# Reordering the start of each gated-attention block, the gated output product, the attention residual add and the activation table load

A Trainium2 kernel in raw Bass, reviewed for correctness before it was run.

## The reference

~~~python
import numpy as np
import jax
import jax.numpy as jnp
def _softmax(x, axis=-1):
    return jax.nn.softmax(x, axis=axis)
def _gelu(x):
    return jax.nn.gelu(x, approximate=True)
def _silu(x):
    return jax.nn.silu(x)
def _sigmoid(x):
    return jax.nn.sigmoid(x)
def _layernorm(x, axis=-1, eps=1e-05):
    m = jnp.mean(x, axis=axis, keepdims=True)
    v = jnp.var(x, axis=axis, keepdims=True)
    return (x - m) / jnp.sqrt(v + eps)
def _scatter_add(tgt, idx, src, axis=0):
    return tgt.at[idx].add(src)
def _segment_sum(src, seg, n):
    return jax.ops.segment_sum(src, seg, n)
kernel_name = 'mk_decoder_postln_d1_seqx_r8_1aae87'
def setup_inputs(seed: int=0):
    np.random.seed(seed)
    _w = jnp.asarray
    def _rec_inputs():
        import jax
        import jax.numpy as jnp
        _rk = jax.random.key(seed)
        x = -0.0002928 + 1 * jax.random.normal(jax.random.fold_in(_rk, 1), (1, 1024, 128), jnp.float32)
        _lenS = 1024 - jax.random.randint(jax.random.fold_in(_rk, 7), (1,), 0, max(1, 1024 // 4) + 1, jnp.int32)
        _lenS2 = 6404 - jax.random.randint(jax.random.fold_in(_rk, 8), (1,), 0, max(1, 6404 // 4) + 1, jnp.int32)
        _ctx_1024P = jax.random.normal(jax.random.fold_in(_rk, 11), (1, 16, 128), jnp.float32)
        _ctx_1024c = jax.random.dirichlet(jax.random.fold_in(_rk, 511), 0.3 * jnp.ones((16,), jnp.float32), (1, 6404))
        _ctx_1024t = jnp.einsum('bsk,bkd->bsd', _ctx_1024c, _ctx_1024P)
        _ctx_1024t = _ctx_1024t * jax.lax.rsqrt(jnp.mean(jnp.square(_ctx_1024t)) + 1e-12) * 0.953939
        ctx_1024 = -1.39393e-06 + 0.999914 * (_ctx_1024t + 0.3 * jax.random.normal(jax.random.fold_in(_rk, 611), (1, 6404, 128), jnp.float32))
        _validS = jnp.arange(1024)[None, :] < _lenS[:, None]
        _validS2 = jnp.arange(6404)[None, :] < _lenS2[:, None]
        _causal = jnp.tril(jnp.ones((1024, 1024), dtype=bool))
        mask_Bx1x1xS2_fk0 = jnp.where(jnp.broadcast_to(_validS2[:, None, None, :], (1, 1, 1, 6404)), 0.0, 1.0).astype(jnp.float32)
        return (x, ctx_1024, mask_Bx1x1xS2_fk0)
    x, ctx_1024, mask_Bx1x1xS2_fk0 = _rec_inputs()
    def _L0_attn_setup():
        import jax, jax.numpy as jnp
        import numpy as np
        D_MODEL = 128
        N_HEADS = 4
        KEY_DIM = 128
        VALUE_DIM = 256
        DK = KEY_DIM // N_HEADS
        DV = VALUE_DIM // N_HEADS
        LOW_RANK = 16
        GATE_NORM = 16.0
        EPS = 1e-05
        def _gla_scan(q, k, v, gk):
            B, H, L, dk = q.shape
            dv = v.shape[-1]
            qs = jnp.moveaxis(q, 2, 0)
            ks_ = jnp.moveaxis(k, 2, 0)
            vs = jnp.moveaxis(v, 2, 0)
            gs = jnp.moveaxis(gk, 2, 0)
            def step(S, inp):
                q_t, k_t, v_t, g_t = inp
                S = S * jnp.exp(g_t)[..., None] + k_t[..., None] * v_t[..., None, :]
                o_t = jnp.einsum('bhk,bhkv->bhv', q_t, S)
                return (S, o_t)
            S0 = jnp.zeros((B, H, dk, dv), q.dtype)
            _, os = jax.lax.scan(step, S0, (qs, ks_, vs, gs))
            return jnp.moveaxis(os, 0, 2)
        key = jax.random.key(seed)
        ks = jax.random.split(key, 10)
        B, L = (2, 256)
        gain = 2.0 ** (-2.5)
        def xavier(k, shape, g=gain):
            fan_in, fan_out = (shape[0], shape[1])
            a = g * np.sqrt(6.0 / (fan_in + fan_out))
            return jax.random.uniform(k, shape, jnp.float32, -a, a)
        return {'x': jax.random.normal(ks[0], (B, L, D_MODEL), jnp.float32), 'Wq': xavier(ks[1], (D_MODEL, KEY_DIM)), 'Wk': xavier(ks[2], (D_MODEL, KEY_DIM)), 'Wv': xavier(ks[3], (D_MODEL, VALUE_DIM)), 'Wg': xavier(ks[4], (D_MODEL, VALUE_DIM)), 'gk_w1': xavier(ks[5], (D_MODEL, LOW_RANK)), 'gk_w2': xavier(ks[6], (LOW_RANK, KEY_DIM)), 'gk_b2': jnp.zeros((KEY_DIM,), jnp.float32), 'g_norm_w': jnp.ones((DV,), jnp.float32), 'Wo': xavier(ks[7], (VALUE_DIM, D_MODEL))}
    _L0_attn_all = _L0_attn_setup()
    _L0_attn_in = {k: v for k, v in _L0_attn_all.items() if k in ('Wq', 'Wk', 'Wv', 'Wg', 'gk_w1', 'gk_w2', 'gk_b2', 'g_norm_w', 'Wo')}
    del _L0_attn_all
    def _L0_xattn_setup():
        import jax, jax.numpy as jnp
        import numpy as np
        B, S, D, H = (2, 256, 128, 16)
        DH = D // H
        def _split_heads(x):
            b, s, _ = x.shape
            return x.reshape(b, s, H, DH).transpose(0, 2, 1, 3)
        key = jax.random.key(seed)
        ks = jax.random.split(key, 8)
        scale = 0.02
        return {'query': jax.random.normal(ks[0], (B, S, D), jnp.float32), 'key': jax.random.normal(ks[1], (B, S, D), jnp.float32), 'value': jax.random.normal(ks[2], (B, S, D), jnp.float32), 'mask': jax.random.randint(ks[3], (B, 1, 1, S), 0, 2).astype(jnp.float32), 'Wq': jax.random.normal(ks[4], (D, D), jnp.float32) * scale, 'bq': jnp.zeros((D,), jnp.float32), 'Wk': jax.random.normal(ks[5], (D, D), jnp.float32) * scale, 'bk': jnp.zeros((D,), jnp.float32), 'Wv': jax.random.normal(ks[6], (D, D), jnp.float32) * scale, 'bv': jnp.zeros((D,), jnp.float32), 'Wo': jax.random.normal(ks[7], (D, D), jnp.float32) * scale, 'bo': jnp.zeros((D,), jnp.float32)}
    _L0_xattn_all = _L0_xattn_setup()
    _L0_xattn_in = {k: v for k, v in _L0_xattn_all.items() if k in ('Wq', 'bq', 'Wk', 'bk', 'Wv', 'bv', 'Wo', 'bo')}
    del _L0_xattn_all
    def _L0_ffn_setup():
        import jax, jax.numpy as jnp
        import numpy as np
        B, S, D, H, E, K = (2, 128, 128, 64, 16, 4)
        HS = 2 * H
        def silu(z):
            return z * jax.nn.sigmoid(z)
        key = jax.random.key(seed)
        ks = jax.random.split(key, 8)
        sc = lambda fan_in: 1.0 / np.sqrt(fan_in)
        x = jax.random.normal(ks[0], (B, S, D), jnp.float32)
        gate_w = jax.random.normal(ks[1], (E, D), jnp.float32) * sc(D)
        ws_in = jax.random.normal(ks[2], (D, HS), jnp.float32) * sc(D)
        vs_in = jax.random.normal(ks[3], (D, HS), jnp.float32) * sc(D)
        ws_out = jax.random.normal(ks[4], (HS, D), jnp.float32) * sc(HS)
        e_win = jax.random.normal(ks[5], (E, D, H), jnp.float32) * sc(D)
        e_vin = jax.random.normal(ks[6], (E, D, H), jnp.float32) * sc(D)
        e_wout = jax.random.normal(ks[7], (E, H, D), jnp.float32) * sc(H)
        return {'x': x, 'gate_w': gate_w, 'ws_in': ws_in, 'vs_in': vs_in, 'ws_out': ws_out, 'e_win': e_win, 'e_vin': e_vin, 'e_wout': e_wout}
    _L0_ffn_all = _L0_ffn_setup()
    _L0_ffn_in = {k: v for k, v in _L0_ffn_all.items() if k in ('gate_w', 'ws_in', 'vs_in', 'ws_out', 'e_win', 'e_vin', 'e_wout')}
    del _L0_ffn_all
    return {'x': x, 'ctx_1024': ctx_1024, 'mask_Bx1x1xS2_fk0': mask_Bx1x1xS2_fk0, 'L0_attn_Wq': _L0_attn_in['Wq'], 'L0_attn_Wk': _L0_attn_in['Wk'], 'L0_attn_Wv': _L0_attn_in['Wv'], 'L0_attn_Wg': _L0_attn_in['Wg'], 'L0_attn_gk_w1': _L0_attn_in['gk_w1'], 'L0_attn_gk_w2': _L0_attn_in['gk_w2'], 'L0_attn_gk_b2': _L0_attn_in['gk_b2'], 'L0_attn_g_norm_w': _L0_attn_in['g_norm_w'], 'L0_attn_Wo': _L0_attn_in['Wo'], 'L0_xattn_Wq': _L0_xattn_in['Wq'], 'L0_xattn_bq': _L0_xattn_in['bq'], 'L0_xattn_Wk': _L0_xattn_in['Wk'], 'L0_xattn_bk': _L0_xattn_in['bk'], 'L0_xattn_Wv': _L0_xattn_in['Wv'], 'L0_xattn_bv': _L0_xattn_in['bv'], 'L0_xattn_Wo': _L0_xattn_in['Wo'], 'L0_xattn_bo': _L0_xattn_in['bo'], 'L0_ffn_gate_w': _L0_ffn_in['gate_w'], 'L0_ffn_ws_in': _L0_ffn_in['ws_in'], 'L0_ffn_vs_in': _L0_ffn_in['vs_in'], 'L0_ffn_ws_out': _L0_ffn_in['ws_out'], 'L0_ffn_e_win': _L0_ffn_in['e_win'], 'L0_ffn_e_vin': _L0_ffn_in['e_vin'], 'L0_ffn_e_wout': _L0_ffn_in['e_wout']}
def reference(x, ctx_1024, mask_Bx1x1xS2_fk0, L0_attn_Wq, L0_attn_Wk, L0_attn_Wv, L0_attn_Wg, L0_attn_gk_w1, L0_attn_gk_w2, L0_attn_gk_b2, L0_attn_g_norm_w, L0_attn_Wo, L0_xattn_Wq, L0_xattn_bq, L0_xattn_Wk, L0_xattn_bk, L0_xattn_Wv, L0_xattn_bv, L0_xattn_Wo, L0_xattn_bo, L0_ffn_gate_w, L0_ffn_ws_in, L0_ffn_vs_in, L0_ffn_ws_out, L0_ffn_e_win, L0_ffn_e_vin, L0_ffn_e_wout):
    import jax
    import jax.numpy as jnp
    def _L0_attn_ref(x, Wq, Wk, Wv, Wg, gk_w1, gk_w2, gk_b2, g_norm_w, Wo):
        import jax, jax.numpy as jnp
        import numpy as np
        D_MODEL = 128
        N_HEADS = 4
        KEY_DIM = 128
        VALUE_DIM = 256
        DK = KEY_DIM // N_HEADS
        DV = VALUE_DIM // N_HEADS
        LOW_RANK = 16
        GATE_NORM = 16.0
        EPS = 1e-05
        def _gla_scan(q, k, v, gk):
            B, H, L, dk = q.shape
            dv = v.shape[-1]
            qs = jnp.moveaxis(q, 2, 0)
            ks_ = jnp.moveaxis(k, 2, 0)
            vs = jnp.moveaxis(v, 2, 0)
            gs = jnp.moveaxis(gk, 2, 0)
            def step(S, inp):
                q_t, k_t, v_t, g_t = inp
                S = S * jnp.exp(g_t)[..., None] + k_t[..., None] * v_t[..., None, :]
                o_t = jnp.einsum('bhk,bhkv->bhv', q_t, S)
                return (S, o_t)
            S0 = jnp.zeros((B, H, dk, dv), q.dtype)
            _, os = jax.lax.scan(step, S0, (qs, ks_, vs, gs))
            return jnp.moveaxis(os, 0, 2)
        B, L, _ = x.shape
        scale = DK ** (-0.5)
        def heads(t, d):
            return t.reshape(B, L, N_HEADS, d).transpose(0, 2, 1, 3)
        q = heads(x @ Wq, DK) * scale
        k = heads(x @ Wk, DK)
        v = heads(x @ Wv, DV)
        gk = heads(jax.nn.log_sigmoid(x @ gk_w1 @ gk_w2 + gk_b2) / GATE_NORM, DK)
        o = _gla_scan(q, k, v, gk)
        o = o.transpose(0, 2, 1, 3)
        g = (x @ Wg).reshape(B, L, N_HEADS, DV)
        rms = o * jax.lax.rsqrt(jnp.mean(o * o, axis=-1, keepdims=True) + EPS)
        o = rms * g_norm_w * (g * jax.nn.sigmoid(g))
        o = o.reshape(B, L, VALUE_DIM)
        return o @ Wo
    def _L0_xattn_ref(query, key, value, mask, Wq, bq, Wk, bk, Wv, bv, Wo, bo):
        import jax, jax.numpy as jnp
        import numpy as np
        B, S, D, H = (2, 256, 128, 16)
        DH = D // H
        def _split_heads(x):
            b, s, _ = x.shape
            return x.reshape(b, s, H, DH).transpose(0, 2, 1, 3)
        q = _split_heads(query @ Wq + bq)
        k = _split_heads(key @ Wk + bk)
        v = _split_heads(value @ Wv + bv)
        logits = jnp.einsum('bhqd,bhkd->bhqk', q, k) / jnp.sqrt(jnp.float32(DH))
        logits = logits + mask * -1000000000.0
        attn = jax.nn.softmax(logits, axis=-1)
        out = jnp.einsum('bhqk,bhkd->bhqd', attn, v)
        out = out.transpose(0, 2, 1, 3).reshape(query.shape[0], -1, D)
        return out @ Wo + bo
    def _L0_ffn_ref(x, gate_w, ws_in, vs_in, ws_out, e_win, e_vin, e_wout):
        import jax, jax.numpy as jnp
        import numpy as np
        B, S, D, H, E, K = (2, 128, 128, 64, 16, 4)
        HS = 2 * H
        def silu(z):
            return z * jax.nn.sigmoid(z)
        b, s, d = x.shape
        T = b * s
        xf = x.reshape(T, d)
        g = jax.nn.sigmoid(xf @ gate_w.T)
        topv, topi = jax.lax.top_k(g, K)
        wn = topv / jnp.sum(topv, axis=-1, keepdims=True)
        combine = jnp.zeros_like(g).at[jnp.arange(T)[:, None], topi].add(wn)
        hin = jnp.einsum('td,edh->eth', xf, e_win)
        vin = jnp.einsum('td,edh->eth', xf, e_vin)
        h = silu(hin) * vin * combine.T[:, :, None]
        routed = jnp.einsum('eth,ehd->td', h, e_wout)
        shared = silu(xf @ ws_in) * (xf @ vs_in) @ ws_out
        return (shared + routed).reshape(b, s, d)
    x = _layernorm(x + _L0_attn_ref(x, L0_attn_Wq, L0_attn_Wk, L0_attn_Wv, L0_attn_Wg, L0_attn_gk_w1, L0_attn_gk_w2, L0_attn_gk_b2, L0_attn_g_norm_w, L0_attn_Wo), axis=-1)
    x = _layernorm(x + _L0_xattn_ref(x, ctx_1024, ctx_1024, mask_Bx1x1xS2_fk0, L0_xattn_Wq, L0_xattn_bq, L0_xattn_Wk, L0_xattn_bk, L0_xattn_Wv, L0_xattn_bv, L0_xattn_Wo, L0_xattn_bo), axis=-1)
    x = _layernorm(x + _L0_ffn_ref(x, L0_ffn_gate_w, L0_ffn_ws_in, L0_ffn_vs_in, L0_ffn_ws_out, L0_ffn_e_win, L0_ffn_e_vin, L0_ffn_e_wout), axis=-1)
    return x
_drawn_inputs = setup_inputs
def setup_inputs(seed=0):
    import zlib
    import numpy as np
    out = dict(_drawn_inputs(seed))
    spreads = {'L0_attn_gk_b2': (0.0, 2.0),
     'L0_attn_g_norm_w': (1.0, 0.6),
     'L0_xattn_bq': (0.0, 0.8),
     'L0_xattn_bk': (0.0, 2.0),
     'L0_xattn_bv': (0.0, 0.1),
     'L0_xattn_bo': (0.0, 0.1)}
    factors = {'L0_attn_gk_w1': 57.667, 'L0_attn_gk_w2': 89.948, 'L0_xattn_Wq': 8.0, 'L0_xattn_Wk': 8.0}
    for name, (base, spread) in spreads.items():
        noise = np.random.default_rng([zlib.crc32(name.encode()), seed]).standard_normal(out[name].shape)
        drawn = base * np.exp(spread * noise) if base else spread * noise
        out[name] = jnp.asarray(drawn.astype(out[name].dtype))
    for name, factor in factors.items():
        out[name] = (out[name] * factor).astype(out[name].dtype)
    return out
~~~

## The kernel before

This version passed the check below.

Parts that the change does not touch are left out, as marked.

~~~python
from contextlib import ExitStack
import concourse.bass as bass
from concourse import mybir
F32 = mybir.dt.float32
BF16 = mybir.dt.bfloat16
U16 = mybir.dt.uint16
ACT = mybir.ActivationFunctionType
ALU = mybir.AluOpType
AX = mybir.AxisListType
P = 128
T = 1024
D = 128
NB, TB = 2, 512
NC = TB // P
GH, DK, DV = 4, 32, 64
LEVELS = 7
SKV = 6404
KT = -(-SKV // P)
SP = KT * P
XH, DH = 16, 8
NHG, HG = 4, 4
GT = 3
NG = KT // GT
STEPS = 4
UNITS = NB * NHG
SPLIT = 48
HALF = 64
ROW_MASK, ROW_SPLIT, ROW_MAX = 0, 3, 51
E, EH, TOPK = 16, 64, 4
NPS = E // 2 + 1
EPS = 1e-5
KC = GT * P
BOUND_MAX = 60.0
K_PART = (0, 0, 0, 1, 1, 2)
Q_PART = (0, 1, 2, 0, 1, 0)
LOAD = 16 * 2 * 6
KP = 3
def build(nc, A, out):
    with ExitStack() as ctx:
        def sb(name, shape, dt=F32):
            return ctx.enter_context(nc.sbuf_tensor(name, shape, dt))
        def sem(name):
            return ctx.enter_context(nc.semaphore(name))
        def dram(name, shape, dt):
            return nc.dram_tensor(name, shape, dt, kind="Internal").ap()
        def rep(ap, axis, n):
            dims = [list(d) for d in ap.ap]
            return bass.AP(ap.tensor, ap.offset, dims[:axis] + [[0, n]] + dims[axis:])
        ps = ctx.enter_context(nc.psum_tensor("ps", [P, 8, 512], F32))
# ... lines 50 to 166 left out
        S = {}
# ... lines 168 to 171 left out
        CTX = ((0, 3), (3, 7), (7, 12), (12, NG))
# ... lines 173 to 194 left out
        LAST = SKV - (KT - 1) * P
        block = ctx.enter_context(nc.Block())
        @block.sync
        def _(sp):
            def load(key):
                for dst, src in loads[key]:
                    sp.dma_start(dst, src).then_inc(s("in_" + key), 16)
            load("xw")
            def load_context(i):
                dst, src = loads["ctx"][i]
                sp.dma_start(dst, src).then_inc(s(f"in_ctx{i}"), 16)
            load_context(0)
            sp.dma_start(wvalid, A["mask"][0:3 * KC].partition_broadcast(P)).then_inc(s("in_wv"), 16)
# ... lines 208 to 302 left out
        def _(pool):
# ... lines 304 to 320 left out
            link(pool.memset(minus_half[:, :], -0.5))
            def rsqrt(n, width):
                pool.wait_ge(s("rs_in"), n)
                pool.tensor_tensor(rs[:, 1, 0:width], rs[:, 0, 0:width], minus_half[:, :].broadcast_to([P, width]),
                                   ALU.pow).then_inc(s("rs_out"), 1)
            for b in range(NB):
                if b == 0:
# ... lines 328 to 332 left out
                for lv in range(LEVELS):
# ... lines 334 to 337 left out
                    link(pool.tensor_tensor(sv[:, :, 0, :], sv[:, :, 0, :],
                                            rep(pv[:, :, 1, m - 1], 2, m), ALU.add))
                    pool.tensor_tensor(pv[:, :, 1, :], pv[:, :, 1, :],
                                       rep(pv[:, :, 0, m - 1], 2, m), ALU.add).then_inc(s("lvl_upd"), 1)
                    pool.wait_ge(s("lvl_upd"), b * LEVELS + lv + 1)
                pool.wait_ge(s("vg_free"), b + 1)
                gw4 = gw.rearrange("p c (h v) -> p (c h) v", v=DV)
                pool.tensor_tensor(gw4, gw4, rep(gnw[:, :], 1, NC * GH), ALU.mult).then_inc(s("gw"), 1)
                rsqrt(2 * b + 1, GH * NC)
                rsqrt(2 * b + 2, NC)
            pool.wait_ge(s("v_aug"), NG)
            pool.wait_ge(s("v_zero"), 1)
# ... lines 350 to 358 left out
            for n in range(2 * NB):
                rsqrt(2 * NB + n + 1, NC)
        @block.scalar
        def _(act):
# ... lines 363 to 366 left out
                ins.then_inc(s("act_order"), 1)
                act.wait_ge(s("act_order"), order[0])
            act.wait_ge(s("centre"), 1)
            for c in range(NG):
                act.wait_ge(s("k_ps"), c + 1)
                if c >= 2:
                    act.wait_ge(s("k_rest"), c - 1)
                    act.wait_ge(s("kn_ps"), c - 1)
                act.activation(kf[:, c % 2, :], ps[:, c % 3, 0:KC], ACT.Identity, bias=kbias[:, 0:1])\
                   .then_inc(s("k_f"), 1)
                act.activation(ksq[:, c % 2, :], ps[:, c % 3, 0:KC], ACT.Square, bias=kbias[:, 0:1])\
                   .then_inc(s("k_sq"), 1)
            act.wait_ge(s("k_parts"), NG)
            act.wait_ge(s("in_gw"), 16 * len(loads["gw"]))
            for b in range(NB):
                act.wait_ge(s("qk_ps"), b + 1)
                act.activation(q_t[:, :], ps[:, 0, :], ACT.Copy, scale=float(DK) ** -0.5)\
                   .then_inc(s("q_sb"), 1)
                act.wait_ge(s("z_ps"), b + 1)
                link(act.activation(z1[:, :], ps[:, 3, :], ACT.Abs, bias=b2[:, 0:1]))
                act.sem_inc(s("abs_sb"), 1)
                link(act.activation(z2[:, :], z1[:, :], ACT.Exp, scale=-1.0))
                act.activation(z1[:, :], z2[:, :], ACT.Ln, bias=1.0).then_inc(s("log_sb"), 1)
                def decays(lv):
                    m = 1 << lv
                    pv = pre[:, :].rearrange("p (n two m) -> p n two m", two=2, m=m)
                    sv = suf[:, :].rearrange("p (n two m) -> p n two m", two=2, m=m)
                    if lv == 0:
                        act.wait_ge(s("gate"), b + 1)
                    else:
                        act.wait_ge(s("lvl_upd"), b * LEVELS + lv)
                    if b * LEVELS + lv >= 2:
                        act.wait_ge(s("lvl_kq"), b * LEVELS + lv - 1)
                    e1 = ek[:, lv % 2, :].rearrange("p (n m) -> p n m", m=m)
                    e2 = eq[:, lv % 2, :].rearrange("p (n m) -> p n m", m=m)
                    act.activation(e1, sv[:, :, 0, :], ACT.Exp, scale=1.0 / 16)
                    act.activation(e2, pv[:, :, 1, :], ACT.Exp, scale=1.0 / 16).then_inc(s("lvl_exp"), 1)
                def spread(lv):
                    n = b * LEVELS + lv
                    act.wait_ge(s("lvl_kq"), n + 1)
                    if n >= 2:
                        act.wait_ge(s("lvl_ps"), n - 1)
                    for h in range(GH):
                        r = slice(DK * h, DK * h + DK)
                        ins = act.activation(qx[r, lv % 2, h, :], q_l[r, lv % 2, :], ACT.Copy)
                    ins.then_inc(s("lvl_qx"), 1)
                decays(0)
                decays(1)
                act.wait_ge(s("qx_zero"), b + 1)
                spread(0)
                act.wait_ge(s("vg_ps"), b + 1)
                if b:
                    act.wait_ge(s("og"), b)
                act.activation(gw, ps[:, 4:8, 256:512], ACT.Tanh, scale=0.5)
                act.activation(v_g, ps[:, 4:8, 0:256], ACT.Copy).then_inc(s("v_sb"), 1)
                for lv in range(2, LEVELS):
                    decays(lv)
                    spread(lv - 1)
                act.wait_ge(s("lvl_upd"), (b + 1) * LEVELS)
                act.activation(z1[:, :], suf[:, :], ACT.Exp, scale=1.0 / 16)
                act.activation(z2[:, :], pre[:, :], ACT.Exp, scale=1.0 / 16)
                act.activation(dec[:, :], pre[:, P - 1:TB:P], ACT.Exp, scale=1.0 / 16)\
                   .then_inc(s("fin_exp"), 1)
                spread(LEVELS - 1)
                act.wait_ge(s("o_ps"), b + 1)
                act.activation(sq, ps[:, 4:8, 0:256], ACT.Square).then_inc(s("o_sq"), 1)
                act.wait_ge(s("ogT_ps"), b + 1)
                act.activation(ogT, ps[:, 0:2, :], ACT.Copy).then_inc(s("ogT_sb"), 1)
                act.wait_ge(s("x1T_ps"), b + 1)
                act.activation(x1T[:, :], ps[:, 3, :], ACT.Copy).then_inc(s("x1T_sb"), 1)
                act.wait_ge(s("bound_sq"), b + 1)
                link(act.activation(bound[:, :], bound[:, :], ACT.Ln))
                act.activation(bound[:, :], bound[:, :], ACT.Exp, scale=0.5).then_inc(s("bound"), 1)
            act.sem_inc(s("s_free"), 2)
            act.wait_ge(s("x1T_sb"), NB)
            with act.Fori(0, UNITS * NG) as g:
                for a in range(STEPS):
                    act.wait_ge(s("scores"), g * STEPS + (a + 1))
                    if a < GT:
                        act.wait_ge(s("p_free"), g * GT + (a + 1))
                    act.activation(prob[:, a, :, :], ps[:, 3 * (a % 2):3 * (a % 2) + 3, :], ACT.Exp)\
                       .then_inc(s("s_free"), 1)
            for b in range(NB):
                act.wait_ge(s("x2T_ps"), b + 1)
                act.activation(x2T[:, b, :], ps[:, 2 + b, :], ACT.Copy).then_inc(s("x2T_sb"), 1)
            for b in range(NB):
                act.wait_ge(s("rt_ps"), b + 1)
                act.activation(rt[:, 1, NC * b:NC * b + NC, :], ps[:, 4 + b, 0:NC * E].rearrange("p (c e) -> p c e", e=E),
                               ACT.Exp, scale=-1.0).then_inc(s("rt_exp"), 1)
            for b in range(NB):
                for p in range(NPS):
                    n = b * NPS + p
                    act.wait_ge(s("h_ps"), n + 1)
                    if n >= 2:
                        act.wait_ge(s("hid"), n - 1)
                    act.activation(hsig[:, n % 2, :], ps[:, 1 + 3 * (n % 2), :], ACT.Tanh, scale=0.5)\
                       .then_inc(s("h_tanh"), 1)
        @block.vector
        def _(dve):
# ... lines 466 to 485 left out
            link(dve.tensor_scalar(wvalid[:, :], wvalid[:, :], 0.0, None, ALU.is_equal))
            link(dve.tensor_reduce(csum[:, 3:4], wvalid[:, :], AX.X, ALU.add))
            for c in range(3):
                dve.wait_ge(s("k_ps"), c + 1)
                link(dve.scalar_tensor_tensor(cjunk[:, :], ps[:, c, 0:KC], xb[:, 1:2], wvalid[:, KC * c:KC * c + KC],
                                              ALU.add, ALU.mult, accum_out=csum[:, c:c + 1]))
            link(dve.tensor_reduce(csum[:, 4:5], csum[:, 0:3], AX.X, ALU.add))
            link(dve.tensor_scalar(viol[:, 0:1], csum[:, 3:4], 1.0, 0.0, ALU.is_ge, ALU.is_equal))
            link(dve.tensor_scalar(csum[:, 3:4], csum[:, 3:4], 1.0, None, ALU.max))
            link(dve.reciprocal(csum[:, 3:4], csum[:, 3:4]))
            link(dve.tensor_tensor(csum[:, 4:5], csum[:, 4:5], csum[:, 3:4], ALU.mult))
            dve.tensor_tensor(kbias[:, :], xb[:, 1:2], csum[:, 4:5], ALU.subtract).then_inc(s("centre"), 1)
            dve.wait_ge(s("in_mask"), 32)
            link(dve.tensor_reduce(mkmin[:, :], mk[:, 0, :], AX.X, ALU.min))
            link(dve.tensor_scalar(viol[0:KT, 1:2], mkmin[:, :], 0.0, 0.0, ALU.is_ge, ALU.is_equal))
            link(dve.tensor_scalar(mk[:, 1, :], mk[:, 0, :], -1e9, None, ALU.mult))
            link(dve.tensor_copy(mkp[:, 0, :], mk[:, 1, :]))
            link(dve.tensor_tensor(mk[:, 0, :], mk[:, 1, :], mkp[:, 0, :], ALU.subtract))
# ... lines 504 to 506 left out
            for c in range(NG + 1):
# ... lines 508 to 514 left out
                    dve.tensor_copy(kp[:, (c - 1) % KP, 1, :], kr[:, (c - 1) % 2, :]).then_inc(s("k_mid"), 1)
                if c < NG:
                    dve.wait_ge(s("v_ps"), c + 1)
                    dve.tensor_tensor(vaug[:, GT * c:GT * c + GT, :, :],
                                      ps[:, 3 + c % 2, 0:GT * P].rearrange("p (a h d) -> p a h d", a=GT, h=XH),
                                      rep(bv[:, :], 1, GT).rearrange("p a (h d) -> p a h d", h=XH), ALU.add)\
                       .then_inc(s("v_aug"), 1)
                if c:
                    dve.wait_ge(s("kn_ps"), c)
                    dve.tensor_reduce(dist[:, c - 1:c], ps[0:XH, 5 + (c - 1) % 2, 0:KC], AX.X, ALU.max)\
                       .then_inc(s("kn_max"), 1)
            dve.wait_ge(s("k_parts"), NG)
            dve.wait_ge(s("kn_max"), NG)
            link(dve.tensor_reduce(dist[:, NG:NG + 1], dist[:, 0:NG], AX.X, ALU.max))
            link(dve.tensor_scalar(dist[:, NG:NG + 1], dist[:, NG:NG + 1], 1.02, None, ALU.mult))
            def rsqrt(src, scale, n, idx):
                dve.tensor_scalar(rs[:, 0, 0:n], src, scale, EPS, ALU.mult, ALU.add).then_inc(s("rs_in"), 1)
                dve.wait_ge(s("rs_out"), idx)
            def norm_stats():
                for c in range(NC - 1):
                    dve.bn_stats(st6[:, c, :], ln_r[:, c, :])
                link(dve.bn_stats(st6[:, NC - 1, :], ln_r[:, NC - 1, :]))
            def norm_root():
                for c in range(NC - 1):
                    dve.bn_aggr(mv[:, c, :], st6[:, c, :])
                link(dve.bn_aggr(mv[:, NC - 1, :], st6[:, NC - 1, :]))
                dve.tensor_scalar(rs[:, 0, 0:NC], mv[:, :, 1], 1.0, EPS, ALU.mult, ALU.add).then_inc(s("rs_in"), 1)
            def norm_apply(b, idx, done):
                dve.wait_ge(s("rs_out"), idx)
                for c in range(NC):
                    ins = dve.tensor_scalar(x1[:, NC * b + c, :], ln_r[:, c, :], mv[:, c, 0:1], rs[:, 1, c:c + 1],
                                            ALU.subtract, ALU.mult)
                link(ins)
                dve.sem_inc(s(done), 1)
            def layer_norm(b, idx, done):
                norm_stats()
                norm_root()
                norm_apply(b, idx, done)
            dve.wait_ge(s("in_gw"), 16 * len(loads["gw"]))
            dve.wait_ge(s("in_cst"), 16 * len(loads["cst"]))
            link(dve.tensor_scalar(gnw[:, :], gnw[:, :], 0.5, None, ALU.mult))
            dve.wait_ge(s("in_x"), 16 * len(loads["x"]))
            for b in range(NB):
                dve.wait_ge(s("low_ps"), b + 1)
                link(dve.tensor_copy(low[:, :], ps[0:16, 2, :]))
                dve.sem_inc(s("low_sb"), 1)
                dve.wait_ge(s("qk_ps"), b + 1)
                dve.tensor_copy(k_t[:, :], ps[:, 1, :]).then_inc(s("k_sb"), 1)
                link(dve.memset(suf[:, :], 0.0))
                dve.wait_ge(s("abs_sb"), b + 1)
                link(dve.tensor_scalar(zm[:, :], ps[:, 3, :], b2[:, 0:1], 0.0, ALU.add, ALU.min))
                dve.wait_ge(s("log_sb"), b + 1)
                dve.tensor_tensor(pre[:, :], zm[:, :], z1[:, :], ALU.subtract).then_inc(s("gate"), 1)
                def decayed(lv):
                    m = 1 << lv
                    n = b * LEVELS + lv
                    dve.wait_ge(s("lvl_exp"), n + 1)
                    if n >= 2:
                        dve.wait_ge(s("lvl_ps"), n - 1)
                    two = lambda t: t.rearrange("p (n two m) -> p n two m", two=2, m=m)
                    one = lambda t: t.rearrange("p (n m) -> p n m", m=m)
                    dve.tensor_tensor(two(k_l[:, lv % 2, :])[:, :, 0, :], two(k_t[:, :])[:, :, 0, :],
                                      one(ek[:, lv % 2, :]), ALU.mult)
                    dve.tensor_tensor(one(q_l[:, lv % 2, :]), two(q_t[:, :])[:, :, 1, :],
                                      one(eq[:, lv % 2, :]), ALU.mult).then_inc(s("lvl_kq"), 1)
                def select(lv):
                    m = 1 << lv
                    dve.wait_ge(s("lvl_ps"), b * LEVELS + lv + 1)
                    bank = 2 * (lv % 2)
                    tgt = a_sc.rearrange("p k (n two m) -> p k n two m", two=2, m=m)[:, :, :, 1, :]
                    src = ps[:, bank:bank + 2, :].rearrange("p b (k n m) -> p (b k) n m", n=P // 2 // m, m=m)
                    msk = rep(lmask[:, lv, 0:P // 2].bitcast(U16), 1, NC * GH)\
                        .rearrange("p k (n m) -> p k n m", m=m)
                    link(dve.copy_predicated(tgt, msk, src))
                    dve.sem_inc(s("a_sel"), 1)
                decayed(0)
                dve.wait_ge(s("diag_ps"), b + 1)
                link(dve.tensor_tensor(a_sc.rearrange("p (c h) t -> p h c t", c=NC),
                                       ps[:, 0:4, :].rearrange("p h (c t) -> p h c t", c=NC),
                                       rep(rep(eye[:, :], 1, NC), 1, GH), ALU.mult))
                dve.sem_inc(s("a_diag"), 1)
                decayed(1)
                for lv in range(LEVELS):
# ... lines 598 to 600 left out
                    if lv == 0:
                        dve.wait_ge(s("v_sb"), b + 1)
                        dve.scalar_tensor_tensor(gw, gw, 1.0, ps[:, 4:8, 256:512], ALU.add, ALU.mult)\
                           .then_inc(s("vg_free"), 1)
                dve.wait_ge(s("fin_exp"), b + 1)
                dve.tensor_tensor(kd, k_t[:, :], z1[:, :], ALU.mult)
                dve.tensor_tensor(qd, q_t[:, :], z2[:, :], ALU.mult).then_inc(s("qkd"), 1)
                dve.wait_ge(s("ktok_ps"), b + 1)
                dve.tensor_copy(ktok[:, :, :], ps[:, 0, :].rearrange("p (c n) -> p c n", c=NC))\
                   .then_inc(s("ktok_sb"), 1)
                dve.wait_ge(s("kv_ps"), b + 1)
                link(dve.tensor_tensor(kvtmp, ps[:, 1:3, :].rearrange("p b (c n) -> p (b c) n", c=2),
                                       rep(bdmask[:, :], 1, NC), ALU.mult))
                for c in range(NC):
                    link(dve.scalar_tensor_tensor(state[:, NC * b + c + 1, :], state[:, NC * b + c, :],
                                                  dec[:, c:c + 1], kvtmp[:, c, :], ALU.mult, ALU.add))
                    dve.sem_inc(s("state_ready"), 1)
                dve.wait_ge(s("o_sq"), b + 1)
                link(dve.tensor_reduce(ssq[:, :], sq.rearrange("p c (h v) -> p (c h) v", v=DV), AX.X, ALU.add))
                rsqrt(ssq[:, :], 1.0 / DV, GH * NC, 2 * b + 1)
                r16 = rep(rs[:, 1, 0:GH * NC], 2, DV).rearrange("p (c h) v -> p c h v", c=NC)
                link(dve.tensor_tensor(og.rearrange("p c (h v) -> p c h v", v=DV),
                                       ps[:, 4:8, 0:256].rearrange("p c (h v) -> p c h v", v=DV), r16, ALU.mult))
                dve.wait_ge(s("gw"), b + 1)
                link(dve.tensor_tensor(og, og, gw, ALU.mult))
                dve.sem_inc(s("og"), 1)
                dve.wait_ge(s("wo_ps"), b + 1)
                link(dve.tensor_tensor(ln_r[:, :, :], ps[:, 2, :].rearrange("p (c d) -> p c d", c=NC),
                                       xtok[:, NC * b:NC * b + NC, :], ALU.add))
                layer_norm(b, 2 * b + 2, "x1_ready")
                dve.wait_ge(s("q2_ps"), b + 1)
                if b:
                    dve.wait_ge(s("q_out"), 16 * b)
                link(dve.tensor_scalar(z1[:, :], ps[:, 0, :], xb[:, 0:1], float(DH) ** -0.5, ALU.add, ALU.mult))
                split3(lambda i: qp[:, i, :], z1[:, :], z2[:, :], "q_parts")
                link(dve.tensor_tensor(qsq[:, :], z1[:, :], z1[:, :], ALU.mult))
                dve.sem_inc(s("q_sq"), 1)
                dve.wait_ge(s("qn_ps"), b + 1)
                dve.tensor_scalar(bound[:, :], ps[0:XH, 2, :], dist[:, NG:NG + 1], 1e-20, ALU.mult, ALU.add)\
                   .then_inc(s("bound_sq"), 1)
                dve.wait_ge(s("bound"), b + 1)
                if b == 0:
                    for i in range(KP):
                        dve.wait_ge(s(f"k_out{i}"), 16 * len(range(i, NG, KP)))
                link(dve.tensor_reduce(bmax[:, :], bound[:, :], AX.X, ALU.max))
                link(dve.tensor_scalar(viol[0:XH, 2 + b:3 + b], bmax[:, :], BOUND_MAX, 0.0, ALU.is_le, ALU.is_equal))
                if b == NB - 1:
                    dve.sem_inc(s("viol"), 1)
                    dve.wait_ge(s("viol_ps"), 1)
                    link(dve.tensor_reduce(vsum[:, :], ps[0:1, 1, 0:4], AX.X, ALU.add))
                    dve.tensor_scalar(flag[:, :], vsum[:, :], 0.0, None, ALU.is_gt).then_inc(s("flag"), 1)
                link(dve.tensor_scalar(mneg[:, b, :], bound[:, :], -1.0, -BOUND_MAX, ALU.mult, ALU.max))
                if b:
                    dve.wait_ge(s("m_out"), 16 * b)
                split3(lambda i: mp[:, i, :], mneg[:, b, :], mneg[:, 2, :], "m_parts")
            dve.sem_inc(s("slot1_free"), 1)
            dve.wait_ge(s("flag"), 1)
            general = dve.value_load(flag[0:1, 0:1], min_val=0, max_val=1)
            with dve.If(general > 0):
                dve.sem_inc(s("m_red"), 2)
                with dve.Fori(0, UNITS) as u:
                    with dve.Fori(0, HG * NC) as r:
# ... lines 663 to 679 left out
                for b in range(NB):
                    dve.wait_ge(s("mT_ps"), b + 1)
                    g_link(dve.tensor_tensor(mneg[:, b, :], mneg[:, b, :], ps[0:XH, 0, :], ALU.subtract))
                    dve.sem_inc(s("mT_free"), 1)
                    if b:
                        dve.wait_ge(s("g_m_out"), 16 * b)
                    split3(lambda i: mp[:, i, :], mneg[:, b, :], mneg[:, 2, :], "g_m_parts", g_link)
                dve.wait_ge(s("g_m_out"), 16 * NB)
            dve.sem_inc(s("o_free"), 1)
            dve.sem_inc(s("o_norm"), 1)
            dve.wait_ge(s("m_out"), 16 * NB)
            def normalise(u):
                dve.wait_ge(s("p_free"), u * KT + (KT + GT))
                dve.tensor_copy(osb[:, bass.ds(u, 1), :], ps[:, 6, :]).then_inc(s("o_free"), 1)
                dve.wait_ge(s("den_ps"), u + 1)
                dve.reciprocal(rden[:, :], ps[:, 7, :]).then_inc(s("rden"), 1)
                dve.wait_ge(s("rden"), u + 1)
                dve.wait_ge(s("o_free"), u + 2)
                dve.tensor_tensor(osb[:, bass.ds(u, 1), :], osb[:, bass.ds(u, 1), :], rep(rden, 1, 1), ALU.mult)\
                   .then_inc(s("o_norm"), 1)
            with dve.Fori(0, UNITS - 1) as u:
                normalise(u)
            dve.wait_ge(s("k_slot_free"), UNITS - 1)
            dve.memset(wox[:, :, :], 0.0).then_inc(s("wox_zero"), 1)
            def add_attention(b):
                dve.wait_ge(s("xo_ps"), b + 1)
                link(dve.tensor_tensor(ln_r[:, :, :], ps[:, 7 - 6 * b, :].rearrange("p (c d) -> p c d", c=NC),
                                       x1[:, NC * b:NC * b + NC, :], ALU.add))
                link(dve.tensor_tensor(ln_r[:, :, :], ln_r[:, :, :], rep(bo[:, :], 1, NC), ALU.add))
                layer_norm(b, 2 * NB + b + 1, "x2_ready")
            dve.wait_ge(s("in_late"), 16 * len(loads["late"]))
            add_attention(0)
            normalise(UNITS - 1)
            add_attention(1)
            for b in range(NB):
                dve.wait_ge(s("rt_exp"), b + 1)
                dve.tensor_copy(rt[:, 0, NC * b:NC * b + NC, :],
                                ps[:, 4 + b, 0:NC * E].rearrange("p (c e) -> p c e", e=E)).then_inc(s("rt_sb"), 1)
            dve.wait_ge(s("rt_sb"), NB)
            for c in range(NB * NC - 1):
                dve.max(top[:, c, :], rt[:, 0, c, :])
            link(dve.max(top[:, NB * NC - 1, :], rt[:, 0, NB * NC - 1, :]))
            link(dve.memset(top[:, :, TOPK:8], 3e38))
            for c in range(NB * NC - 1):
                dve.match_replace(rt[:, 2, c, :], top[:, c, :], rt[:, 0, c, :], -3e38)
            link(dve.match_replace(rt[:, 2, NB * NC - 1, :], top[:, NB * NC - 1, :], rt[:, 0, NB * NC - 1, :], -3e38))
            link(dve.tensor_scalar(rt[:, 1, :, :], rt[:, 1, :, :], 1.0, None, ALU.add))
            link(dve.reciprocal(rt[:, 1, :, :], rt[:, 1, :, :]))
            link(dve.scalar_tensor_tensor(rt[:, 1, :, :], rt[:, 2, :, :], -3e38, rt[:, 1, :, :], ALU.is_equal, ALU.mult))
            link(dve.tensor_reduce(wsum[:, 0, :], rt[:, 1, :, :], AX.X, ALU.add))
            link(dve.reciprocal(wsum[:, 1, :], wsum[:, 0, :]))
            link(dve.tensor_tensor(rt[:, 1, :, :], rt[:, 1, :, :], rep(wsum[:, 1, :], 2, E), ALU.mult))
            link(dve.tensor_copy(cb, rt[:, 1, :, :]))
            link(dve.tensor_copy(comb[:, :, 0:E], cb))
# ... lines 734 to 736 left out
            link(dve.tensor_tensor(comb[:, :, 2 * E:3 * E], rt[:, 2, :, :], comb[:, :, E:2 * E], ALU.subtract))
            dve.sem_inc(s("comb"), 1)
            for b in range(NB):
                dve.wait_ge(s("cT_ps"), b + 1)
                dve.tensor_copy(combT[:, b, :], ps[0:3 * E, 7 * b, :]).then_inc(s("combT"), 1)
            def add_experts(b):
                dve.wait_ge(s("y_mm"), (b + 1) * NPS)
                link(dve.tensor_tensor(ln_r[:, :, :], ps[:, 7 * (1 - b), :].rearrange("p (c d) -> p c d", c=NC),
                                       x1[:, NC * b:NC * b + NC, :], ALU.add))
            for b in range(NB):
                for p in range(NPS):
# ... lines 748 to 755 left out
                    h = hsig[:, n % 2, :]
                    link(dve.scalar_tensor_tensor(h, h, 1.0, ps[:, bank, :], ALU.add, ALU.mult))
                    if p:
                        link(dve.tensor_tensor(h, h, ps[:, bank + 2, :], ALU.mult))
                    link(dve.scalar_tensor_tensor(hid[:, n % 2, :], h, 0.5, ps[:, bank + 1, :], ALU.mult, ALU.mult))
                    dve.sem_inc(s("hid"), 1)
                    if b and p == 1:
                        add_experts(0)
# ... lines 764 to 771 left out
        def _(pe):
            mm = pe.matmul
            pe.wait_ge(s("in_xw"), 16 * len(loads["xw"]))
            pe.wait_ge(s("ctx_pad"), 1)
            def key_chunk(c):
# ... lines 777 to 779 left out
                if c >= 3:
                    pe.wait_ge(s("k_sq"), c - 2)
                mm(ps[:, c % 3, 0:KC], xw[:, 1, :], ctxT[:, KC * c:KC * c + KC], start=True, stop=True)\
                    .then_inc(s("k_ps"), 1)
            def key_squares(c):
                pe.wait_ge(s("k_sq"), c + 1)
                if c >= 2:
                    pe.wait_ge(s("kn_max"), c - 1)
                mm(ps[0:XH, 5 + c % 2, 0:KC], hsel[:, :], ksq[:, c % 2, :], start=True, stop=True)\
                    .then_inc(s("kn_ps"), 1)
            def value_chunk(c):
                if c >= 2:
                    pe.wait_ge(s("v_aug"), c - 1)
                for i in range(GT):
                    ins = mm(ps[:, 3 + c % 2, P * i:P * i + P], ctxT[:, KC * c + P * i:KC * c + P * i + P],
                             xw[:, 2, :], start=True, stop=True)
                ins.then_inc(s("v_ps"), 1)
            key_chunk(0)
# ... lines 798 to 804 left out
            key_squares(NG - 1)
            pe.wait_ge(s("v_ps"), NG)
            pe.sem_inc(s("ctx_used"), 1)
            pe.wait_ge(s("in_gw"), 16 * len(loads["gw"]))
            pe.wait_ge(s("in_x"), 16 * len(loads["x"]))
            pe.wait_ge(s("in_cst"), 16 * len(loads["cst"]))
            pe.wait_ge(s("k_sq"), NG)
            pe.wait_ge(s("v_aug"), NG)
            pe.wait_ge(s("kn_max"), NG)
            for b in range(NB):
                xb_ = xT[:, TB * b:TB * b + TB]
                if b:
                    pe.wait_ge(s("q_parts"), b)
                    pe.wait_ge(s("x1T_sb"), b)
                mm(ps[0:16, 2, :], w1[:, :], xb_, start=True, stop=True).then_inc(s("low_ps"), 1)
                mm(ps[:, 0, :], wqk[:, 0, :], xb_, start=True, stop=True)
                mm(ps[:, 1, :], wqk[:, 1, :], xb_, start=True, stop=True).then_inc(s("qk_ps"), 1)
                pe.wait_ge(s("low_sb"), b + 1)
                mm(ps[:, 3, :], w2[:, :], low[:, :], start=True, stop=True).then_inc(s("z_ps"), 1)
                for c in range(NC):
                    ins = mm(ps[:, 4 + c, :], xT[:, TB * b + P * c:TB * b + P * c + P],
                             wvg[:, :, :].rearrange("p a n -> p (a n)"), start=True, stop=True)
                ins.then_inc(s("vg_ps"), 1)
                def heads_scores(bank, keys, queries, width):
                    for c in range(NC):
                        for h in range(GH):
                            r = slice(DK * h, DK * h + DK)
                            ins = mm(ps[:, bank + h, width * c:width * c + width], keys[r, P * c:P * c + P],
                                     queries[r, width * c:width * c + width], start=True, stop=True)
                    return ins
                pe.wait_ge(s("q_sb"), b + 1)
                pe.wait_ge(s("k_sb"), b + 1)
                pe.wait_ge(s("gate"), b + 1)
                heads_scores(0, k_t[:, :], q_t[:, :], P).then_inc(s("diag_ps"), 1)
                for lv in range(LEVELS):
                    pe.wait_ge(s("lvl_qx"), b * LEVELS + lv + 1)
# ... lines 841 to 844 left out
                    for c in range(NC):
                        ins = mm(ps[:, 2 * (lv % 2) + c // 2, 256 * (c % 2):256 * (c % 2) + 256],
                                 k_l[:, lv % 2, P * c:P * c + P],
                                 qx[:, lv % 2, :, P // 2 * c:P // 2 * c + P // 2], start=True, stop=True)
                    ins.then_inc(s("lvl_ps"), 1)
                pe.wait_ge(s("a_sel"), (b + 1) * LEVELS)
# ... lines 851 to 856 left out
                for c in range(NC):
                    ins = mm(ps[:, 1 + c // 2, 256 * (c % 2):256 * (c % 2) + 256], ktok[:, c, :], v_g[:, c, :],
                             start=True, stop=True)
                ins.then_inc(s("kv_ps"), 1)
                pe.wait_ge(s("vg_free"), b + 1)
                for c in range(NC):
                    for h in range(GH):
                        mm(ps[:, 4 + c, DV * h:DV * h + DV], a_sc[:, GH * c + h, :], v_g[:, c, DV * h:DV * h + DV],
                           start=(h == 0), stop=False, skip_group_check=True)
                for c in range(NC):
                    if NC * b + c:
                        pe.wait_ge(s("state_ready"), NC * b + c)
                    ins = mm(ps[:, 4 + c, 0:256], qd[:, P * c:P * c + P], state[:, NC * b + c, :],
                             start=False, stop=True, skip_group_check=True)
                ins.then_inc(s("o_ps"), 1)
                pe.wait_ge(s("og"), b + 1)
                pe.wait_ge(s("state_ready"), NC * (b + 1))
                for a in range(2):
                    for c in range(NC):
                        ins = pe.transpose(ps[:, a, P * c:P * c + P], og[:, c, P * a:P * a + P], eye[:, :])
                ins.then_inc(s("ogT_ps"), 1)
                pe.wait_ge(s("ogT_sb"), b + 1)
                for c in range(NC):
                    for a in range(2):
                        ins = mm(ps[:, 2, P * c:P * c + P], ogT[:, a, P * c:P * c + P], wo[:, a, :],
                                 start=(a == 0), stop=(a == 1))
                ins.then_inc(s("wo_ps"), 1)
# ... lines 884 to 887 left out
                pe.wait_ge(s("x1T_sb"), b + 1)
                mm(ps[:, 0, :], xw[:, 0, :], x1T[:, :], start=True, stop=True).then_inc(s("q2_ps"), 1)
                pe.wait_ge(s("q_sq"), b + 1)
                mm(ps[0:XH, 2, :], hsel[:, :], qsq[:, :], start=True, stop=True).then_inc(s("qn_ps"), 1)
                pe.wait_ge(s("bound_sq"), b + 1)
            pe.wait_ge(s("viol"), 1)
            mm(ps[0:1, 1, 0:4], onesf[:, :], viol[:, :], start=True, stop=True).then_inc(s("viol_ps"), 1)
            pe.wait_ge(s("q_in0"), 16 * 14)
            pe.wait_ge(s("k_rows0"), 16 * 8)
# ... lines 897 to 1030 left out
            for n in range(NB * NPS + 1):
                if n < NB * NPS:
# ... lines 1033 to 1036 left out
                    if n == 1:
                        pe.wait_ge(s("rt_exp"), NB)
                        pe.wait_ge(s("rt_sb"), NB)
                    mm(ps[:, bank, :], win[:, p, :], x2T[:, b, :], start=True, stop=True).then_inc(s("h_ps"), 1)
                    mm(ps[:, bank + 1, :], vin[:, p, :], x2T[:, b, :], start=True, stop=True)\
                        .then_inc(s("hv_ps"), 1)
# ... lines 1043 to 1063 left out
def kernel(**inputs):
# ... lines 1065 to 1071 left out
    aps = {k: nc.dram_tensor("in_" + k, v.shape, mybir.dt.from_np(v.dtype), kind="ExternalInput").ap()
           for k, v in arrays.items()}
    y = nc.dram_tensor("y", (T, D), F32, kind="ExternalOutput").ap()
# ... lines 1075 to 1111 left out
~~~

## The change

The change shortens the dependency chains around each block's first stage. TensorE issues the gate path (low-rank, key, `z`) before the query projection, which gets its own semaphore `qt_ps`. VectorE picks up the next block's low-rank and key results while ScalarE is still computing the bound.

The gated output is multiplied by the gate while GpSimd computes the reciprocal root, and `x1 + bo` is formed before the attention projection arrives. ScalarE also loads the log/exp table set ahead of the wait for `o_ps`, so that the load overlaps idle time.

~~~diff
--- before.py
+++ after.py
@@ -378,16 +378,16 @@
                    .then_inc(s("k_sq"), 1)
             act.wait_ge(s("k_parts"), NG)
             act.wait_ge(s("in_gw"), 16 * len(loads["gw"]))
             for b in range(NB):
-                act.wait_ge(s("qk_ps"), b + 1)
-                act.activation(q_t[:, :], ps[:, 0, :], ACT.Copy, scale=float(DK) ** -0.5)\
-                   .then_inc(s("q_sb"), 1)
                 act.wait_ge(s("z_ps"), b + 1)
                 link(act.activation(z1[:, :], ps[:, 3, :], ACT.Abs, bias=b2[:, 0:1]))
                 act.sem_inc(s("abs_sb"), 1)
                 link(act.activation(z2[:, :], z1[:, :], ACT.Exp, scale=-1.0))
                 act.activation(z1[:, :], z2[:, :], ACT.Ln, bias=1.0).then_inc(s("log_sb"), 1)
+                act.wait_ge(s("qt_ps"), b + 1)
+                act.activation(q_t[:, :], ps[:, 0, :], ACT.Copy, scale=float(DK) ** -0.5)\
+                   .then_inc(s("q_sb"), 1)
                 def decays(lv):
                     m = 1 << lv
                     pv = pre[:, :].rearrange("p (n two m) -> p n two m", two=2, m=m)
                     sv = suf[:, :].rearrange("p (n two m) -> p n two m", two=2, m=m)
@@ -427,8 +427,9 @@
                 act.activation(z2[:, :], pre[:, :], ACT.Exp, scale=1.0 / 16)
                 act.activation(dec[:, :], pre[:, P - 1:TB:P], ACT.Exp, scale=1.0 / 16)\
                    .then_inc(s("fin_exp"), 1)
                 spread(LEVELS - 1)
+                act.preload_act_table_set("natural_log_exp_and_others")
                 act.wait_ge(s("o_ps"), b + 1)
                 act.activation(sq, ps[:, 4:8, 0:256], ACT.Square).then_inc(s("o_sq"), 1)
                 act.wait_ge(s("ogT_ps"), b + 1)
                 act.activation(ogT, ps[:, 0:2, :], ACT.Copy).then_inc(s("ogT_sb"), 1)
@@ -526,11 +527,8 @@
             dve.wait_ge(s("k_parts"), NG)
             dve.wait_ge(s("kn_max"), NG)
             link(dve.tensor_reduce(dist[:, NG:NG + 1], dist[:, 0:NG], AX.X, ALU.max))
             link(dve.tensor_scalar(dist[:, NG:NG + 1], dist[:, NG:NG + 1], 1.02, None, ALU.mult))
-            def rsqrt(src, scale, n, idx):
-                dve.tensor_scalar(rs[:, 0, 0:n], src, scale, EPS, ALU.mult, ALU.add).then_inc(s("rs_in"), 1)
-                dve.wait_ge(s("rs_out"), idx)
             def norm_stats():
                 for c in range(NC - 1):
                     dve.bn_stats(st6[:, c, :], ln_r[:, c, :])
                 link(dve.bn_stats(st6[:, NC - 1, :], ln_r[:, NC - 1, :]))
@@ -553,14 +551,15 @@
             dve.wait_ge(s("in_gw"), 16 * len(loads["gw"]))
             dve.wait_ge(s("in_cst"), 16 * len(loads["cst"]))
             link(dve.tensor_scalar(gnw[:, :], gnw[:, :], 0.5, None, ALU.mult))
             dve.wait_ge(s("in_x"), 16 * len(loads["x"]))
-            for b in range(NB):
+            def block_start(b):
                 dve.wait_ge(s("low_ps"), b + 1)
-                link(dve.tensor_copy(low[:, :], ps[0:16, 2, :]))
-                dve.sem_inc(s("low_sb"), 1)
+                dve.tensor_copy(low[:, :], ps[0:16, 2, :]).then_inc(s("low_sb"), 1)
                 dve.wait_ge(s("qk_ps"), b + 1)
                 dve.tensor_copy(k_t[:, :], ps[:, 1, :]).then_inc(s("k_sb"), 1)
+            block_start(0)
+            for b in range(NB):
                 link(dve.memset(suf[:, :], 0.0))
                 dve.wait_ge(s("abs_sb"), b + 1)
                 link(dve.tensor_scalar(zm[:, :], ps[:, 3, :], b2[:, 0:1], 0.0, ALU.add, ALU.min))
                 dve.wait_ge(s("log_sb"), b + 1)
@@ -616,14 +615,15 @@
                                                   dec[:, c:c + 1], kvtmp[:, c, :], ALU.mult, ALU.add))
                     dve.sem_inc(s("state_ready"), 1)
                 dve.wait_ge(s("o_sq"), b + 1)
                 link(dve.tensor_reduce(ssq[:, :], sq.rearrange("p c (h v) -> p (c h) v", v=DV), AX.X, ALU.add))
-                rsqrt(ssq[:, :], 1.0 / DV, GH * NC, 2 * b + 1)
-                r16 = rep(rs[:, 1, 0:GH * NC], 2, DV).rearrange("p (c h) v -> p c h v", c=NC)
-                link(dve.tensor_tensor(og.rearrange("p c (h v) -> p c h v", v=DV),
-                                       ps[:, 4:8, 0:256].rearrange("p c (h v) -> p c h v", v=DV), r16, ALU.mult))
+                dve.tensor_scalar(rs[:, 0, :], ssq[:, :], 1.0 / DV, EPS, ALU.mult, ALU.add).then_inc(s("rs_in"), 1)
                 dve.wait_ge(s("gw"), b + 1)
-                link(dve.tensor_tensor(og, og, gw, ALU.mult))
+                link(dve.tensor_tensor(og, ps[:, 4:8, 0:256], gw, ALU.mult))
+                dve.wait_ge(s("rs_out"), 2 * b + 1)
+                r16 = rep(rs[:, 1, 0:GH * NC], 2, DV)
+                og4 = og.rearrange("p c (h v) -> p (c h) v", v=DV)
+                link(dve.tensor_tensor(og4, og4, r16, ALU.mult))
                 dve.sem_inc(s("og"), 1)
                 dve.wait_ge(s("wo_ps"), b + 1)
                 link(dve.tensor_tensor(ln_r[:, :, :], ps[:, 2, :].rearrange("p (c d) -> p c d", c=NC),
                                        xtok[:, NC * b:NC * b + NC, :], ALU.add))
@@ -637,8 +637,10 @@
                 dve.sem_inc(s("q_sq"), 1)
                 dve.wait_ge(s("qn_ps"), b + 1)
                 dve.tensor_scalar(bound[:, :], ps[0:XH, 2, :], dist[:, NG:NG + 1], 1e-20, ALU.mult, ALU.add)\
                    .then_inc(s("bound_sq"), 1)
+                if b + 1 < NB:
+                    block_start(b + 1)
                 dve.wait_ge(s("bound"), b + 1)
                 if b == 0:
                     for i in range(KP):
                         dve.wait_ge(s(f"k_out{i}"), 16 * len(range(i, NG, KP)))
@@ -701,12 +703,12 @@
                 normalise(u)
             dve.wait_ge(s("k_slot_free"), UNITS - 1)
             dve.memset(wox[:, :, :], 0.0).then_inc(s("wox_zero"), 1)
             def add_attention(b):
+                link(dve.tensor_tensor(ln_r[:, :, :], x1[:, NC * b:NC * b + NC, :], rep(bo[:, :], 1, NC), ALU.add))
                 dve.wait_ge(s("xo_ps"), b + 1)
-                link(dve.tensor_tensor(ln_r[:, :, :], ps[:, 7 - 6 * b, :].rearrange("p (c d) -> p c d", c=NC),
-                                       x1[:, NC * b:NC * b + NC, :], ALU.add))
-                link(dve.tensor_tensor(ln_r[:, :, :], ln_r[:, :, :], rep(bo[:, :], 1, NC), ALU.add))
+                link(dve.tensor_tensor(ln_r[:, :, :], ln_r[:, :, :],
+                                       ps[:, 7 - 6 * b, :].rearrange("p (c d) -> p c d", c=NC), ALU.add))
                 layer_norm(b, 2 * NB + b + 1, "x2_ready")
             dve.wait_ge(s("in_late"), 16 * len(loads["late"]))
             add_attention(0)
             normalise(UNITS - 1)
@@ -816,12 +818,12 @@
                 if b:
                     pe.wait_ge(s("q_parts"), b)
                     pe.wait_ge(s("x1T_sb"), b)
                 mm(ps[0:16, 2, :], w1[:, :], xb_, start=True, stop=True).then_inc(s("low_ps"), 1)
-                mm(ps[:, 0, :], wqk[:, 0, :], xb_, start=True, stop=True)
                 mm(ps[:, 1, :], wqk[:, 1, :], xb_, start=True, stop=True).then_inc(s("qk_ps"), 1)
                 pe.wait_ge(s("low_sb"), b + 1)
                 mm(ps[:, 3, :], w2[:, :], low[:, :], start=True, stop=True).then_inc(s("z_ps"), 1)
+                mm(ps[:, 0, :], wqk[:, 0, :], xb_, start=True, stop=True).then_inc(s("qt_ps"), 1)
                 for c in range(NC):
                     ins = mm(ps[:, 4 + c, :], xT[:, TB * b + P * c:TB * b + P * c + P],
                              wvg[:, :, :].rearrange("p a n -> p (a n)"), start=True, stop=True)
                 ins.then_inc(s("vg_ps"), 1)
~~~

## The check

The check is the build for the chip, then a run in the instruction-level simulator with its race detector on. The run must end, and the outputs must be finite and agree with the reference within bounds. The ways it can end:

A. it passes
B. a data race: two accesses to the same memory (SBUF, PSUM or DRAM) that nothing orders, a PSUM bank conflict among them
C. a semaphore race: a wait that different increments can meet, or an increment or clear that is not ordered with a wait and can change what the wait sees
D. deadlock or hang: instructions wait on each other for ever, whether the build finds the cycle, the simulator stops, or the run times out
E. NaN or inf turns up in an output or on the way
F. wrong values: finite, but they differ from the reference by more than the check allows
G. a read of memory that was never written or still holds another tile's data, or an access out of bounds
H. the build refuses the kernel: no space, an operand or instruction that the hardware rules do not allow, or a check of the builder such as low-precision accumulation
I. the chip stops the program with an error

## The review, before the run

**Deadlock at the hoisted `block_start(1)`.** VectorE now waits for `low_ps >= 2` and `qk_ps >= 2` inside trip 0, after its `bound_sq` increment. To get there, TensorE needs `bound_sq >= 1`, `q_parts >= 1` and `x1T_sb >= 1`. All three are produced before this point, and none needs `bound`. `block_start` runs once per block, so `low_sb` and `k_sb` still reach 2. There is no cycle.

**Start of a block.** TensorE does low, k, waits `low_sb`, then z, q, vg, then waits `q_sb`, `k_sb`, `gate`. ScalarE does `z_ps`, Abs, Exp, Ln, then `qt_ps`, `q_sb`. VectorE needs only `abs_sb` and `log_sb` for `gate`. Each wait is met by earlier work. `qt_ps` gets one increment per block against waits of 1 and 2.

**PSUM banks in block 1.**
- Bank 2 (low): the last reader is the `bound` tensor_scalar. TensorE waits for `bound_sq` at the end of the trip.
- Bank 1 (k): the last reader is the `ogT` copy, which `ogT_sb` orders.
- Bank 3 (z): the last reader is the `x1T` copy, which `x1T_sb` orders.
- Bank 0 (q): the last reader is VectorE's `z1` projection, which `q_parts` orders.
- Banks 4–7 (vg) may now be written during VectorE's trip-0 tail. Their last reader is the `og` product, which precedes `og`, and TensorE waited for that. The tail reads no PSUM when `b == 0` beyond the two `block_start` copies.
- The diagonal scores rewrite banks 0–3 only after `q_sb`, `k_sb`, `low_sb` and `gate`.

**SBUF reuse.** ScalarE can now write `z1`, `z2` and `q_t` for block 1 while VectorE is still in the trip-0 tail. The last trip-0 reader of `z1` is the `qsq` product. It is linked before `bound_sq`, and ScalarE waited for `bound_sq`. The remaining tail touches only `bound`, `bmax`, `viol`, `mneg` and `mp`. `low` and `k_t` are rewritten only after TensorE matmuls that follow their last TensorE readers. `block_start(1)` now precedes the `k_out` waits, but block 0 already wrote the same buffers before those waits.

**`q_t` read by VectorE.** `decayed(0)` waits for `lvl_exp`, incremented by a later ScalarE instruction than the `q_t` copy. The old code already relied on in-order completion there: `e1` carries no semaphore of its own. The dropped link on `low` is harmless because the copy itself now increments `low_sb`, and VectorE rewrites `low` only after `low_ps >= 2`, which TensorE raises after its `low_sb` wait of block 0.

**`og`.** `sq` has been reduced under a link, so ScalarE has left banks 4–7. GpSimd does its `gw` product before it waits for `rs_in`, so waiting for `gw` after incrementing `rs_in` is safe. `rs[:, 1]` is read after `rs_out >= 2b+1`, and that read is linked before the next `rs_in`. Only one operand of the product is in PSUM. The two products commute up to fp32 rounding.

`rs[:, 0, :]` must be 16 wide and `og` must be contiguous across `(c h)`. Both declarations are out of sight. Width 16 is the largest used, and `gw` and `sq` already take the same view.

**`add_attention`.** `ln_r` is free because `norm_apply` ends in a link. `x1` is written only by VectorE. `bo` is read earlier than before but still after the `in_late` wait. The load list is hidden, though the placement of that wait points to `bo`. The new sum differs only in rounding.

**Table load.** `act.preload_act_table_set("natural_log_exp_and_others")` touches no tensor. The Trainium skill's "ScalarE: Activation LUTs" lists a set of that name holding both exp and ln, and says a back-end pass puts a load before each activation that needs one. So the preload should cost only time if misplaced. The method is not seen elsewhere in the shown code, so a build refusal cannot be closed by a line.

**Least trusted place:** that call, then the hidden shapes of `rs` and `og`.

Chances: A 83, B 4, C 1, D 2, E 1, F 2, G 1, H 5, I 1.

Forecast: A.

## The result

The version passed the check.

## Which parts matter

Each of these was run through the same check:

- the change without its part at lines 382 to 384 (from `act.wait_ge(s("qk_ps"), b + 1)`) of the kernel before: read memory that it had not written, or went out of bounds ("RuntimeError: Attempt to read data for psum tensor ps (id: 1) accessed memory that's partially uninitialized")
- the change without its part at lines 820 to 824 (from `mm(ps[:, 0, :], wqk[:, 0, :], xb_, start=True, stop=True)`) of the kernel before: deadlocked ("DeadlockException: Deadlock detected! / simulate(): machine quiescent with 15 timeline(s) still parked — deadlock: /   core 0 I-1417: parked on SemWait { wait: SyncWait { sync_type: semaphore, id: 152, ant_name: Some("lvl_exp"), wait_mode: sem_ge_imm, wait_value: Some(1), wait_reg: None }, receive_overhead_ns: 7 }")

## Why

**The query projection and its semaphore.** This place is decided by runs. TensorE now issues low, key and `z` before `mm(ps[:, 0, :], wqk[:, 0, :], xb_, start=True, stop=True).then_inc(s("qt_ps"), 1)`. So `qk_ps` still covers bank 1 but no longer covers bank 0. ScalarE copies bank 0 after `act.wait_ge(s("qt_ps"), b + 1)`, with one increment per block against waits of 1 and 2.

With the old wait and copy at lines 382 to 384 kept, the check ended with "accessed memory that's partially uninitialized". In the code shown, bank 0 had until then held only key chunks, `ps[:, c % 3, 0:KC]`, which is 384 of its 512 columns. The early copy reads all 512, so 128 columns were never written. That fits the word "partially". In block 1 the same early read could find old finite data there instead (not run).

With the TensorE part at lines 820 to 824 left out, nothing shown increments `qt_ps`. ScalarE's code runs Abs, Exp, Ln, then the `qt_ps` wait, then the `q_t` copy, and only then `decays(0)`, which increments `lvl_exp`. VectorE's code increments `gate` and then reaches `decayed(0)`, whose first wait is for `lvl_exp` at 1, since `n` is 0. The tool names exactly that wait. VectorE waits for ScalarE, and ScalarE waits for an increment that no instruction makes. TensorE, past `z_ps`, would likewise stop at `q_sb`.

**The `z` path ahead of the query.** Within a block, ScalarE waits for `z_ps` before Abs, Exp and Ln, and VectorE waits for `low_ps`, `qk_ps`, `abs_sb` and `log_sb` before it raises `gate`. TensorE's wait for `low_sb` comes after it has issued `low_ps` and `qk_ps`, and its waits for `q_sb`, `k_sb` and `gate` come after both `z_ps` and `qt_ps`. The new order therefore has no cycle.

**`block_start(b + 1)` in trip 0.** VectorE has already passed `q_parts` and `bound_sq` there, and `x1T_sb` was needed before `q2_ps`. Those are the waits that TensorE meets before it issues `low_ps` and `qk_ps` for block 1. Had the call stood before the `bound_sq` increment, TensorE would wait for `bound_sq` and VectorE for `low_ps` for ever (not run).

**Banks at the start of block 1.** Bank 0 is covered by `q_parts`, bank 1 by `ogT_sb`, bank 2 by `bound_sq`, bank 3 by `x1T_sb`, and banks 4 to 7 by `og`. ScalarE and VectorE copy from different banks: `q_t` from bank 0, `k_t` from bank 1.

**`z1` and `z2` reused early.** ScalarE can begin block 1 while VectorE finishes trip 0. It has waited for `bound_sq`, which VectorE raises after `split3` and after the linked `qsq` product. Beyond the two `block_start(1)` copies, the tail in the code shown uses `bound`, `bmax`, `viol`, `mneg` and `mp`.

**The gated product.** `rs_in` is incremented before `dve.wait_ge(s("gw"), b + 1)`, and GpSimd's `gw` product precedes its own `rs_in` wait, so neither blocks the other. The first product is linked before the second reads `og`. `o_sq` shows that ScalarE has finished with banks 4 to 7.

**The residual.** `x1 + bo` is linked before the second add. The sum changes only in rounding.

**Not settled.** No run isolates `block_start`, the `og` order, the residual or the table preload. For these the pass and the code are all there is. That the preload or the new order saves time is not run.

## On a chip

The skill page "ScalarE: Activation LUTs" says that an activation missing from the active table set raises no fault and gives a smooth wrong result, so a run on a chip should compare values around the new preload. VectorE reads `q_t` after `lvl_exp`, which a later ScalarE instruction raises; this rests on ScalarE completing in order, and the simulator's pass alone does not prove that for the chip.

## The review in hindsight

The forecast of a pass was right. The steps that decided it were the per-engine trace of the block start, "`qt_ps` gets one increment per block against waits of 1 and 2", and the list of a last reader for every bank that block 1 rewrites. The run without the TensorE part confirms that this increment carries the kernel.

One gap is real but harmless. The review says ScalarE can now write `z1`, `z2` and `q_t` early, but then names a last reader only for `z1`. `z2` is handed to `split3` for the query parts, and `q_t` was last read in the `qd` product and by the diagonal scores. All of these come before `bound_sq`, so the conclusion stands.

The review also says nothing of what `qk_ps` stopped covering. The run that kept the old copy shows that this matters: the same wait now vouches for bank 1 but not for bank 0.

## What to carry to other kernels

When a matmul is moved behind the one that carries a semaphore, list every reader that used that semaphore as proof for the moved output, and give each a wait that covers it. Move the producer's increment and the consumer's wait together: here the old wait and copy, when kept, read unwritten PSUM, and the new wait without its increment hung. A hang may be reported at a wait further down the chain, so follow it back until a semaphore with too few increments or a true cycle appears.
